# A change to a kernel

A Trainium2 kernel in raw Bass. Each change is traced through the code before it is run; then its result is given, and at the end why.

## The inputs

From the reference program:

~~~python
kernel_name = 'mk_xattn_ffn_d2_seqx_r8_c4bdf8'
~~~

The reference program's inputs, by name, type and shape:

~~~text
x: float32 [16, 64, 512]
ctx_4096: float32 [16, 64, 512]
mask_BxSxS2_ff0: float32 [16, 64, 64]
L0_xattn_wq: float32 [512, 4096]
L0_xattn_wk: float32 [512, 1024]
L0_xattn_wv: float32 [512, 1024]
L0_xattn_wo: float32 [4096, 512]
L0_ffn_w_gate: float32 [1376, 512]
L0_ffn_w_up: float32 [1376, 512]
L0_ffn_w_down: float32 [512, 1376]
L1_xattn_Wq: float32 [512, 4096]
L1_xattn_Wk: float32 [512, 1024]
L1_xattn_Wv: float32 [512, 1024]
L1_xattn_Wo: float32 [4096, 512]
L1_xattn_q_norm_w: float32 [128]
L1_xattn_k_norm_w: float32 [128]
L1_ffn_gamma: float32 [512]
L1_ffn_beta: float32 [512]
L1_ffn_w1: float32 [512, 512]
L1_ffn_b1: float32 [512]
L1_ffn_w3: float32 [512, 512]
L1_ffn_b3: float32 [512]
~~~

## The kernel

This version passes the check below. Parts that the changes do not touch are left out, as marked.

~~~python
from contextlib import ExitStack
import concourse.bass as bass
from concourse import mybir
F32 = mybir.dt.float32
F32R = mybir.dt.float32r
BF16 = mybir.dt.bfloat16
I32 = mybir.dt.int32
ACT = mybir.ActivationFunctionType
ALU = mybir.AluOpType
AX = mybir.AxisListType
P = 128
NB, S, DM = 16, 64, 512
TOK = NB * S
NT = TOK // P
KT = DM // P
HD = 128
NQ, NKV = 32, 8
GROUP = NQ // NKV
BANK = 512
HALF = TOK // BANK
# ... lines 21 to 25 left out
ROUND = 1.5 * 2.0 ** 23
QMAX = 127.0
class Count:
    def __init__(self, sem, per=0, credit=0):
        self.sem, self.per, self.credit = sem, per, credit
    def start(self, eng):
        eng.sem_inc(self.sem, self.credit)
    def need(self, eng, it, n):
        assert n + self.credit > 0
        eng.wait_ge(self.sem, it * self.per + (self.credit + n))
class Chain:
    def __init__(self, eng, sem, per=0):
        self.eng, self.sem, self.per, self.n = eng, sem, per, 0
    def step(self, ins, it=0):
# ... lines 40 to 44 left out
def split_product(eng, out, terms, first=True, last=True):
    n = 0
    for lhs_hi, lhs_lo, rhs_hi, rhs_lo in terms:
        for a, b in ((lhs_hi, rhs_hi), (lhs_lo, rhs_hi), (lhs_hi, rhs_lo)):
            ins = eng.matmul(out, a, b, start=(first and n == 0), stop=(last and n == 3 * len(terms) - 1))
# ... lines 50 to 62 left out
def need(eng, sem, n):
    if n > 0:
        eng.wait_ge(sem, n)
# ... lines 66 to 112 left out
def load_inputs(nc, st, x, q_norm, k_norm, rope_cos, rope_sin, rope_cos_rows, rope_sin_rows):
    with ExitStack() as ctx:
# ... lines 115 to 125 left out
        def _(eng):
# ... lines 127 to 129 left out
            eng.affine_select(out=st.ident[:], in_=st.ident[:], compare_op=ALU.not_equal, fill=1.0,
                              base=0, pattern=[[-1, P]], channel_multiplier=1).then_inc(consts, 1)
# ... lines 132 to 149 left out
def rsqrt(chain, eng, v, y, t, it=0):
    chain.step(eng.tensor_scalar(y.bitcast(I32), v.bitcast(I32), -0.5, RSQRT_SEED, ALU.mult, ALU.add), it)
    for n in range(3):
        chain.step(eng.tensor_tensor(t, y, y, ALU.mult), it)
        chain.step(eng.scalar_tensor_tensor(t, t, -0.5, v, ALU.mult, ALU.mult), it)
        last = eng.scalar_tensor_tensor(y, t, 1.5, y, ALU.add, ALU.mult)
# ... lines 156 to 158 left out
def norm_columns(nc, st, tag, weights, together=False, ctx_t=None):
    with ExitStack() as ctx:
        def sb(name, shape, dt=F32):
            return ctx.enter_context(nc.sbuf_tensor(f"{tag}_{name}", shape, dt))
# ... lines 163 to 167 left out
        xn_done, turned, rounded, drained = (st.sem(f"{tag}_{n}") for n in ("xn", "turned", "rounded", "drained"))
        if ctx_t is not None:
            stage = sb("stage", [P, KT, TOK])
            ctx_landed = [st.sem(f"{tag}_ctx_landed{k}") for k in range(KT)]
# ... lines 172 to 200 left out
        def _(eng):
            chain = Chain(eng, chained)
            def lower(t):
                eng.wait_ge(rounded, t + 1)
                eng.tensor_tensor(dest(st.kv_lo, t), src(t), raw(dest(st.kv_hi, t)), ALU.subtract).then_inc(drained, 1)
            for t in range(NT):
                ins = eng.bn_aggr(agg[:, t], st.stats[:, t])
# ... lines 208 to 210 left out
            def normalise(t):
                if t >= 2:
                    eng.wait_ge(turned, t - 1)
                eng.tensor_scalar(xn[:, t % 2], st.x[:, t], agg[:, t, 0:1], rstd[:, t:t + 1],
                                  ALU.subtract, ALU.mult).then_inc(xn_done, 1)
# ... lines 216 to 224 left out
        def _(eng):
            def round_columns(t):
                eng.wait_ge(turned, t + 1)
                eng.activation(dest(st.kv_hi, t), src(t), ACT.Copy).then_inc(rounded, 1)
            def round_ctx(k):
                eng.wait_ge(ctx_landed[k], 16)
                eng.activation(ctx_dest(st.kv_hi, k), ctx_src(k), ACT.Copy).then_inc(ctx_rounded, 1)
# ... lines 232 to 238 left out
        def _(eng):
            for t in range(NT):
                eng.wait_ge(xn_done, t + 1)
                if t >= 4:
                    eng.wait_ge(drained, t - 3)
                for k in range(KT):
                    last = eng.transpose(cols[t % 4][:, k * P:(k + 1) * P], xn[:, t % 2, k * P:(k + 1) * P],
# ... lines 246 to 260 stand in the diff
        def on_keys(name, shape, dt=F32):
            return scope.enter_context(nc.sbuf_tensor(f"{tag}_{name}", shape, dt, side="right"))
        self.y = on_keys("y", [P, NT, DM])
        self.w_raw = on_keys("w_raw", [P, 2, KT, DM])
        self.w_t, self.x_t = on_keys("w_t", [P, 2, KT, DM], BF16), on_keys("x_t", [P, self.RING, KT, P], BF16)
        self.diag, self.w_row = on_keys("diag", [P, 2, KT, P]), on_keys("w_row", [P, 2, DM])
        self.rows = {name: on_keys(name, [P, DM]) for name in self.row_sources}
        self.w_top, self.w_scale, self.w_inv = (sb(n, [P, 2, KT]) for n in ("w_top", "w_scale", "w_inv"))
        self.agg = sb("agg", [P, NT, 2])
        self.var, self.rstd, self.tmp, self.shift = (sb(n, [P, NT]) for n in ("var", "rstd", "tmp", "shift"))
# ... lines 271 to 305 stand in the diff
        for o in range(KT):
            eng.tensor_scalar(self.w_raw[:, l, o], self.w_raw[:, l, o], self.w_inv[:, l, o:o + 1], ROUND, ALU.mult, ALU.add)\
               .then_inc(self.w_lined, 1)
# ... lines 309 to 320 stand in the diff
        for o in range(KT):
            last = eng.matmul(self.proj[job % 4][:, o * P:(o + 1) * P], self.st.ones[:], self.diag[:, l, o],
                              start=True, stop=True)
# ... lines 324 to 342 stand in the diff
                                     ALU.mult, ALU.add))
        chain.step(rsqrt(chain, eng, self.var[:, some], self.rstd[:, some], self.tmp[:, some]))
# ... lines 345 to 351 stand in the diff
        if t == 0:
            eng.wait_ge(self.rows_landed, 64)
        eng.wait_ge(self.normed, t + 1)
        eng.tensor_tensor(self.y[:, t], self.y[:, t], self.rows["gamma"][:], ALU.mult).then_inc(self.weighted, 1)
    def base(self, eng, t):
        eng.wait_ge(self.normed, t + 1)
        eng.tensor_tensor(self.st.x[:, t], self.st.x[:, t], self.rows["b3"][:], ALU.add).then_inc(self.based, 1)
    def find_scale(self, eng, chain, n):
        l, t = self.ITEMS[n]
        if l == 0:
            eng.wait_ge(self.weighted, t + 1)
            if t == 0:
                eng.wait_ge(self.rows_landed, 64)
            chain.step(eng.tensor_tensor(self.y[:, t], self.y[:, t], self.rows["beta"][:], ALU.add))
        else:
            eng.wait_ge(self.gelued, t + 1)
        one = slice(n, n + 1)
        chain.step(eng.tensor_reduce(self.top[:, one], self.y[:, t], AX.X, ALU.max, apply_absolute_value=True))
        chain.step(eng.tensor_scalar(self.scale[:, one], self.top[:, one], 1.0 / QMAX, 1e-8, ALU.mult, ALU.max))
        eng.reciprocal(self.inv[:, one], self.scale[:, one]).then_inc(self.inverted, 1)
    def round(self, eng, n):
        l, t = self.ITEMS[n]
        eng.wait_ge(self.inverted, n + 1)
# ... lines 375 to 396 stand in the diff
                              start=(k == 0), stop=(k == KT - 1))
        last.then_inc(self.proj_full, 1)
    def dequant(self, eng, n):
# ... lines 400 to 411 stand in the diff
        eng.wait_ge(self.biased, t + 1)
# ... lines 413 to 421 stand in the diff
    TKH = NBH * KL // BANK
    SJ = TJ = TKH
    UNITS = 4 * NKV
    w_hi, w_lo, w_split = weights.hi, weights.lo, weights.split
    def filling(g, n):
# ... lines 427 to 439 left out
    proj_job, turn_job, att_job, turned_by = {}, {}, {}, {}
    def number(*what):
        proj_job[what] = len(proj_job)
        if what[0] in ("kv", "q"):
            turn_job[what] = len(turn_job)
# ... lines 445 to 454 left out
    for u in range(UNITS):
        g, n = divmod(u, 4)
        for i, what in enumerate(filling(g, n)):
            number(*what)
            if i == 0 and not rope and u + 1 < UNITS:
                number("sum", u + 1)
        if u + 2 < UNITS:
            number("q", u + 2, 0), number("q", u + 2, 1)
        for i in range(TJ):
# ... lines 464 to 487 stand in the diff
    with ExitStack() as ctx:
        def sb(name, shape, dt=F32):
            return ctx.enter_context(nc.sbuf_tensor(f"{tag}_{name}", shape, dt))
        def sem(name):
            return st.sem(f"{tag}_{name}")
# ... lines 493 to 508 left out
        proj = [ctx.enter_context(nc.psum_tensor(f"{tag}_proj{i}", [P, BANK], F32)) for i in range(4)]
        sco = [ctx.enter_context(nc.psum_tensor(f"{tag}_sco{i}", [P, BANK], F32)) for i in range(2)]
        att = [ctx.enter_context(nc.psum_tensor(f"{tag}_att{i}", [P, BANK], F32)) for i in range(2)]
        proj_full, proj_drained = sem("proj_full"), sem("proj_drained")
# ... lines 513 to 516 left out
        inverted, normed, v_copied = sem("inverted"), sem("normed"), sem("v_copied")
# ... lines 518 to 533 left out
        def key_bank(g, h, i):
            return sco[(SJ * key_unit(g, h) + i) % 2]
        def att_bank(*what):
            return att[att_job[what] % 2]
        def att_room(*what):
            before = att_job[what] - 2
            kind = att_kind[before] if before >= 0 else None
# ... lines 541 to 555 stand in the diff
        def _(eng):
            if rope:
                for g in range(2):
                    eng.dma_start(mask_sb[64 * g:64 * g + 64], mask.rearrange("b q k -> q b k")).then_inc(mask_landed, 16)
            for n in range(RAW_SLOTS, len(weights.turns)):
# ... lines 561 to 563 left out
            if tail:
                eng.wait_ge(proj_full, proj_job["q", UNITS - 1, 1] + 1)
# ... lines 566 to 568 left out
        def _(eng):
            def kv_job(g, h, j):
# ... lines 571 to 580 left out
                last.then_inc(proj_full, 1)
            def q_job(u, a):
# ... lines 583 to 586 left out
                split_product(eng, proj[job % 4][:], [
                    (heads(w_hi[:, chunk])[:, k], heads(w_lo[:, chunk])[:, k], x_cols(st.kv_hi, k, h), x_cols(st.kv_lo, k, h))
                    for k in range(KT)]).then_inc(proj_full, 1)
            def q_sums(u):
# ... lines 591 to 600 left out
                last.then_inc(proj_full, 1)
            def turn_keys(g, h):
                need(eng, sco_drained, SJ * key_unit(g, h))
# ... lines 604 to 612 left out
            def scores(u):
                g, h = u // 4, u % 4 // 2
                if rope:
                    eng.wait_ge(rotated, turn_job["q", u, 1] + 1)
                else:
                    eng.wait_ge(proj_drained, proj_job["q", u, 1] + 1)
                eng.wait_ge(keys_copied, TKH * (2 * g + h + 1))
                for i in range(SJ):
                    job = u * SJ + i
                    need(eng, sco_drained, job - 1)
                    for c in range(NBH // SJ):
                        b = NBH // SJ * i + c
                        key, cols = slice((NBH * h + b) * KL, (NBH * h + b + 1) * KL), slice(c * KL, (c + 1) * KL)
                        if rope:
                            for a in range(2):
                                last = eng.matmul(sco[job % 2][S * a:S * a + S, cols], q_cols[:, u % 4, b, a, :],
                                                  k_cols[:, key], start=True, stop=True)
                        else:
                            last = eng.matmul(sco[job % 2][:, cols], q_cols[:, u % 4, b, :, :], k_cols[:, key],
                                              start=True, stop=True)
                    last.then_inc(sco_full, 1)
            def turn(u):
                flat = probs[:, u % 2].rearrange("p b k -> p (b k)")
                eng.wait_ge(normed, u + 1)
                for i in range(TJ):
                    turned, out = att_room("turn", u, i)
                    need(eng, turned_copied, turned)
                    need(eng, out_drained, out)
                    if i:
                        eng.wait_ge(normed_late, u + 1)
                    bank = att_bank("turn", u, i)
                    for c in range(4):
                        last = eng.transpose(bank[:, c * P:(c + 1) * P], flat[:, (4 * i + c) * P:(4 * i + c + 1) * P],
                                             st.ident[:])
                    last.then_inc(att_full, 1)
            def weigh(u):
                g, h = u // 4, u % 4 // 2
                room = [att_room("out", u, i) for i in range(2)]
                eng.wait_ge(v_copied, KVH * (2 * g + h + 1))
                if rope:
                    eng.wait_ge(turned_copied, max(turned_by["turn", u, 0] + 1, room[0][0], room[1][0]))
                    need(eng, out_drained, max(room[0][1], room[1][1]))
# ... lines 655 to 663 left out
                for i in range(2):
                    eng.wait_ge(turned_copied, max(turned_by["turn", u, i] + 1, room[i][0]))
                    need(eng, out_drained, room[i][1])
# ... lines 667 to 671 left out
            def project(g, h, t, p):
                job = proj_job["out", g, h, t]
                eng.wait_ge(w_split, weights.ready(g, C_O + 2 * p + 1))
                eng.wait_ge(out_drained, 2 * (4 * g + 2 * h + p + 1))
                if p == 0:
                    room(eng, job)
                last = split_product(eng, proj[job % 4][:], [
                    (o_hi[:, a, 2 * t:2 * t + 2, :], o_lo[:, a, 2 * t:2 * t + 2, :], w_hi[:, C_O + a], w_lo[:, C_O + a])
                    for a in (2 * p, 2 * p + 1)], first=(p == 0), last=(p == 1))
                if p == 1:
                    last.then_inc(proj_full, 1)
# ... lines 683 to 689 left out
            def fill_rest(work):
                for i, what in enumerate(work[1:]):
                    if what[0] == "kv":
                        kv_job(*what[1:])
                        continue
                    if i:
                        project(*what[1:], 0)
                    project(*what[1:], 1)
# ... lines 698 to 708 left out
            for u in range(UNITS - 2):
                scores(u)
                work = filling(*divmod(u, 4))
# ... lines 712 to 715 left out
                turn(u)
                q_job(u + 2, 1)
                if keys_after(u):
                    turn_keys(*keys_after(u))
                weigh(u)
            u, g = UNITS - 2, NKV - 1
            scores(u)
# ... lines 723 to 735 stand in the diff
                weigh(u + 1)
# ... lines 737 to 759 stand in the diff
            def rope_k(g, h, j):
                what = "kv", g, h, j
                job, r, half = proj_job[what], turn_job[what], HD // 2
                bank = proj[job % 4][:].rearrange("p (b w d) -> p b w d", b=2, w=2)
                a, b = (t[:, r % 2, 0:2 * HD].rearrange("p (b d) -> p b d", b=2) for t in (turn_a, turn_b))
                eng.wait_ge(v_copied, KVH * (2 * g + h) + j + 1)
                need(eng, rotated, r - 1)
                eng.tensor_tensor(a, bank[:, :, 0], st.rope_cos_rows[:].unsqueeze(1).broadcast_to([P, 2, HD]), ALU.mult)
                for src, dst in ((half, 0), (0, half)):
                    sin = st.rope_sin_rows[:, dst:dst + half].unsqueeze(1).broadcast_to([P, 2, half])
                    last = eng.tensor_tensor(b[:, :, dst:dst + half], bank[:, :, 0, src:src + half], sin, ALU.mult)
                last.then_inc(proj_drained, 1)
            def rope_q(u, i):
# ... lines 773 to 775 left out
                eng.wait_ge(proj_full, job + 1)
                need(eng, rotated, r - 1)
                eng.tensor_tensor(a, bank, st.rope_cos[:].unsqueeze(1).broadcast_to([P, NBH, S]), ALU.mult)
                for src, dst in ((64, 0), (0, 64)):
                    sin = st.rope_sin[src:src + 64].unsqueeze(1).broadcast_to([64, NBH, S])
                    last = eng.tensor_tensor(b[dst:dst + 64], bank[src:src + 64], sin, ALU.mult)
                last.then_inc(proj_drained, 1)
            def take_k(g, h, j):
# ... lines 784 to 786 left out
                eng.tensor_copy(k_rows[:, 2 * j:2 * j + 2], bank[:, :, 0]).then_inc(proj_drained, 1)
                if j % 2 == 1:
                    i = j // 2
                    eng.tensor_reduce(k_sum[:, 4 * i:4 * i + 4], k_squares[:, i], AX.X, ALU.add).then_inc(k_summed, 1)
# ... lines 791 to 794 left out
            def take_q(u, a):
# ... lines 796 to 799 left out
                eng.tensor_copy(q_cols[:, u % 4, :, a, :], proj[job % 4][:].rearrange("p (b s) -> p b s", s=S))\
                   .then_inc(proj_drained, 1)
            def q_means(u):
# ... lines 803 to 805 left out
                eng.wait_ge(proj_full, job + 1)
                eng.tensor_scalar(q_mean[:, u % 2], proj[job % 4][:, 0:NBH], 1.0 / HD, RMS_EPS, ALU.mult, ALU.add)\
                   .then_inc(proj_drained, 1)
            def q_refine(u):
                if rope:
                    return
                eng.wait_ge(proj_drained, proj_job["sum", u] + 1)
                chain.step(rsqrt(chain, eng, q_mean[:, u % 2], q_rms[:, u % 2], q_tmp[:, u % 2]))
            def scale_scores(u):
                h = u % 4 // 2
                if not rope:
                    for i in range(SJ):
                        job, n = u * SJ + i, NBH // SJ
                        eng.wait_ge(sco_full, job + 1)
                        ins = eng.tensor_reduce(top[:, u % 2, n * i:n * (i + 1)],
# ... lines 821 to 827 left out
                eng.scalar_tensor_tensor(probs[:, u % 2], bank, SM_SCALE, mask_sb[:, NBH * h:NBH * (h + 1)],
                                         ALU.mult, ALU.add).then_inc(sco_drained, 1)
# ... lines 830 to 834 left out
            def add_up(u):
                if rope:
                    eng.wait_ge(expd, u + 1)
                    chain.step(eng.tensor_reduce(total[:, u % 2], probs[:, u % 2], AX.X, ALU.add))
                    eng.reciprocal(total[:, u % 2], total[:, u % 2]).then_inc(inverted, 1)
                    return
                eng.wait_ge(sco_drained, SJ * (u + 1))
                eng.reciprocal(total[:, u % 2], total[:, u % 2]).then_inc(inverted, 1)
                eng.wait_ge(inverted, u + 1)
                half = probs[:, u % 2, NBH // 2:]
                eng.tensor_tensor(half, half, total[:, u % 2, NBH // 2:].unsqueeze(2)
                                  .broadcast_to([P, NBH // 2, KL]), ALU.mult).then_inc(normed_late, 1)
            def out_low(u):
                for i in range(2):
                    eng.wait_ge(out_rounded, 2 * u + i + 1)
                    bank = att_bank("out", u, i)[:].rearrange("p (b g s) -> p b g s", g=2, s=S)
                    eng.tensor_tensor(o_slice(o_lo, u, i), bank, raw(o_slice(o_hi, u, i)), ALU.subtract)\
                       .then_inc(out_drained, 1)
            def add_out(g, h, t):
                job, row = proj_job["out", g, h, t], 4 * h + t
# ... lines 855 to 861 stand in the diff
                        eng.bn_stats(st.stats[:, row], st.x[:, row]).then_inc(st.stats_done, 1)
            def take(what):
                if what[0] == "out":
                    add_out(*what[1:])
                elif rope:
# ... lines 867 to 878 left out
            for u in range(UNITS - 2):
                work = filling(*divmod(u, 4))
# ... lines 881 to 886 left out
                if len(work) > 1:
                    take(work[-1])
                q_refine(u + 1)
                take_q(u + 2, 0)
                take_q(u + 2, 1)
                out_low(u)
            u, g = UNITS - 2, NKV - 1
# ... lines 894 to 903 stand in the diff
                out_low(u)
                add_up(u + 1)
                out_low(u + 1)
# ... lines 907 to 939 stand in the diff
                if g == NKV:
                    return
                for chunk in chunks:
                    weights.round_chunk(eng, weights.turn_of[g, chunk])
            def copy_v(g, h, j):
                job, half, pair = proj_job["kv", g, h, j], 2 * g + h, tile_of(h, j)
                bank = proj[job % 4][:].rearrange("p (b w d) -> p b w d", b=2, w=2)
                eng.wait_ge(proj_full, job + 1)
# ... lines 948 to 951 left out
                eng.activation(v_rows[:, pair:pair + 2], bank[:, :, 1], ACT.Copy).then_inc(v_copied, 1)
            def square_q(u, a):
# ... lines 954 to 956 left out
                eng.wait_ge(proj_full, job + 1)
                eng.activation(squares[:, u % 2, :, a, :], proj[job % 4][:].rearrange("p (b s) -> p b s", s=S), ACT.Square)\
                   .then_inc(q_squared, 1)
            def copy_keys(g, h):
                for i in range(TKH):
                    eng.wait_ge(keys_full, TKH * (2 * g + h) + i + 1)
                    part = slice((TKH * h + i) * BANK, (TKH * h + i + 1) * BANK)
                    eng.activation(k_cols[:, part], key_bank(g, h, i)[:], ACT.Copy,
                                   scale=1.0 if rope else st.qk_norm[:, 0:1]).then_inc(keys_copied, 1)
            def exponentials(u):
# ... lines 967 to 971 left out
                for b in range(NBH):
                    i, c = b // (NBH // SJ), b % (NBH // SJ)
                    one = slice(b, b + 1)
                    ins = eng.activation(probs[:, u % 2, b], sco[(u * SJ + i) % 2][:, c * KL:(c + 1) * KL], ACT.Exp,
                                         bias=low[:, u % 2, one], scale=q_rms[:, u % 2, one],
                                         accum_out=total[:, u % 2, one])
                    if c == NBH // SJ - 1:
                        ins.then_inc(sco_drained, 1)
            def copy_turned(u):
                for i in range(TJ):
                    slot = u % 2 if rope else i
                    eng.wait_ge(att_full, att_job["turn", u, i] + 1)
                    eng.activation(probs_t[:, slot], att_bank("turn", u, i)[:], ACT.Copy).then_inc(turned_copied, 1)
            def round_out(u):
                for i in range(2):
                    eng.wait_ge(att_full, att_job["out", u, i] + 1)
                    bank = att_bank("out", u, i)[:].rearrange("p (b g s) -> p b g s", g=2, s=S)
                    if i == 0:
                        g, h = u // 4, u % 4 // 2
                        done = (g, 0) if h == 1 else (g - 1, 1)
                        if done[0] >= 0:
                            eng.wait_ge(proj_full, proj_job["out", *done, 3] + 1)
                    eng.activation(o_slice(o_hi, u, i), bank, ACT.Copy).then_inc(out_rounded, 1)
# ... lines 995 to 1018 left out
            u = UNITS - 2
            exponentials(u)
            copy_turned(u)
            exponentials(u + 1)
            round_out(u)
            if not tail:
# ... lines 1025 to 1061 stand in the diff
                if g == NKV:
                    return
                for chunk in chunks:
                    weights.split_chunk(eng, weights.turn_of[g, chunk])
            def rotate(*what):
                if not rope:
                    return
                r = turn_job[what]
                eng.wait_ge(proj_drained, proj_job[what] + 1)
# ... lines 1071 to 1078 left out
                eng.tensor_tensor(dst, a, b, ALU.add).then_inc(rotated, 1)
# ... lines 1080 to 1087 left out
            def normalise(u):
                eng.wait_ge(inverted, u + 1)
                n = NBH if rope else NBH // 2
                eng.tensor_tensor(probs[:, u % 2, 0:n], probs[:, u % 2, 0:n],
                                  total[:, u % 2, 0:n].unsqueeze(2).broadcast_to([P, n, KL]), ALU.mult)\
                   .then_inc(normed, 1)
# ... lines 1094 to 1099 left out
            for u in range(UNITS - 2):
                g, n = divmod(u, 4)
                work = [what for what in filling(g, n) if what[0] == "kv"]
# ... lines 1103 to 1117 left out
                    split_w(g, C_O, C_O + 1)
                rotate("q", u + 2, 1)
                if n == 0:
                    split_w(g, C_O + 2, C_O + 3)
            normalise(UNITS - 2)
# ... lines 1123 to 1152 stand in the diff
class FfnWeights:
    def __init__(self, nc, st, scope, tag, w_gate_t, w_up_t, w_down_t):
        self.raw = scope.enter_context(nc.sbuf_tensor(f"{tag}_w_raw", [P, 3, KT * P], F32))
        self.gu_hi, self.gu_lo = (scope.enter_context(nc.sbuf_tensor(f"{tag}_gu_{n}", [P, 2, 2, KT, P], F32R))
                                  for n in ("hi", "lo"))
# ... lines 1158 to 1193 left out
def int_ffn(nc, st, tag, weights):
    QBITS = 128.0
    PAIRS = 2 * HALF
    with ExitStack() as ctx:
        def sb(name, shape, dt=F32):
            return ctx.enter_context(nc.sbuf_tensor(f"{tag}_{name}", shape, dt))
# ... lines 1200 to 1203 left out
        banks = [ctx.enter_context(nc.psum_tensor(f"{tag}_bank{i}", [P, BANK], F32)) for i in range(8)]
# ... lines 1205 to 1208 left out
        pair_drained = count("pair_drained", HALF, PAIRS)
# ... lines 1210 to 1246 left out
        def _(eng):
            def body(c, sub, m, m_next):
# ... lines 1249 to 1252 left out
                for h in range(HALF):
                    pair_full.need(eng, c, h + 1)
                    pair_drained.need(eng, c, h + 1 - HALF)
# ... lines 1256 to 1286 left out
        def _(eng):
# ... lines 1288 to 1290 left out
            def body(c, sub, m, m_next):
                chain.n = 0
                def multiply(h):
                    gated.need(eng, c, h + 1)
                    clipped.need(eng, c, h + 1 - HALF)
                    eng.tensor_tensor(val[:m, h], banks[4 * sub + 2 * h + 1][:m], act[:m, h], ALU.mult)\
                       .then_inc(pair_drained.sem, 1)
# ... lines 1298 to 1346 left out
def build(nc, a, out):
    st = State()
    with ExitStack() as ctx:
        st.sem = lambda name: ctx.enter_context(nc.semaphore(name))
        def sb(name, shape, dt=F32):
            return ctx.enter_context(nc.sbuf_tensor(name, shape, dt))
        st.x = sb("x_rows", [P, NT, DM])
        st.ident, st.ones = sb("ident", [P, P]), sb("ones", [P, P])
        st.qk_norm = sb("qk_norm", [P, 1])
        st.stats = sb("stats", [P, NT, 6])
        st.stats_done = st.sem("stats_done")
# ... lines 1358 to 1362 left out
        with columns_scope("kv0", 2 * TOK) as scope:
            st.rope_cos, st.rope_sin = (scope.enter_context(nc.sbuf_tensor(n, [P, S], F32)) for n in ("rope_cos", "rope_sin"))
            st.rope_cos_rows, st.rope_sin_rows = (
                scope.enter_context(nc.sbuf_tensor(n, [P, HD], F32)) for n in ("rope_cos_rows", "rope_sin_rows"))
# ... lines 1367 to 1395 left out
    for name, given, turn in LAYOUT:
# ... lines 1397 to 1412 left out
~~~

## The check

Each version is built for the chip and then run in the instruction-level simulator with its race detector on. The run must end, and the outputs must be finite and agree with the reference within bounds. A version can fail by a data race, a semaphore race, a deadlock, NaN or inf, wrong values, a read of memory that it has not written, or a refusal by the build. The simulator fills memory that was never written with NaN and refuses most reads of bytes that still belong to an earlier tile.

## Change 1, to the kernel above

~~~diff
--- before.py
+++ after.py
@@ -246,15 +246,18 @@
                                          st.ident[:])
                 last.then_inc(turned, 1)
 class QuantFfn:
-    ITEMS = [(l, HALF * 2 * h + t) for h in range(HALF) for l in range(2) for t in range(HALF * 2)]
+    ITEMS = [(l, t) for l in range(2) for t in range(NT)]
+    FLIPS = [("w", 0, k) for k in range(KT)] + [("x", n) for n in range(7)] + [("w", 1, k) for k in range(KT)] + [
+        ("x", n) for n in range(7, 16)]
     RING = 4
+    LATE = (13, 15)
     def __init__(self, nc, st, scope, tag, gamma, beta, w1, b1, w3, b3, out):
         def sb(name, shape, dt=F32):
             return scope.enter_context(nc.sbuf_tensor(f"{tag}_{name}", shape, dt))
         def sem(name):
             return st.sem(f"{tag}_{name}")
         self.st = st
-        self.at = {item: n for n, item in enumerate(self.ITEMS)}
+        self.flip_of = {what: n for n, what in enumerate(self.FLIPS)}
         self.weights = [w.rearrange("(o p) i -> p o i", p=P) for w in (w1, w3)]
         self.row_sources = {"gamma": gamma, "beta": beta, "b1": b1, "b3": b3}
         self.out_rows = out.rearrange("b s d -> (b s) d").rearrange("(t p) d -> p t d", p=P)
@@ -271,35 +274,38 @@
         self.top, self.scale, self.inv = (sb(n, [P, len(self.ITEMS)]) for n in ("top", "scale", "inv"))
         self.rows_landed, self.out_landed = sem("rows_landed"), sem("out_landed")
         self.w_landed = [sem(f"w_landed{l}") for l in range(2)]
-        self.w_inverted, self.w_lined, self.w_copied = (sem(f"w_{n}") for n in ("inverted", "lined", "copied"))
-        self.diag_done, self.w_rowed = sem("diag_done"), sem("w_rowed")
+        self.w_inverted, self.w_lined = sem("w_inverted"), sem("w_lined")
+        self.diag_done = sem("diag_done")
         self.stats_taken, self.scaled, self.normed = sem("stats_taken"), sem("scaled"), sem("normed")
         self.weighted, self.inverted, self.lined = sem("weighted"), sem("inverted"), sem("lined")
-        self.x_turned, self.x_copied = sem("x_turned"), sem("x_copied")
-        self.biased, self.gelued, self.based, self.summed = sem("biased"), sem("gelued"), sem("based"), sem("summed")
-    def share(self, banks, job_of, room, proj_full, proj_drained, drained):
+        self.flipped, self.copied = sem("flipped"), sem("copied")
+        self.biased, self.gelued, self.based = sem("biased"), sem("gelued"), sem("based")
+        self.summed = [sem("summed"), sem("summed_late")]
+    def share(self, banks, job_of, room, proj_full, proj_drained):
         self.proj, self.turned = banks
-        self.job_of, self.room, self.proj_full, self.proj_drained, self.drained = job_of, room, proj_full, proj_drained, drained
+        self.job_of, self.room, self.proj_full, self.proj_drained = job_of, room, proj_full, proj_drained
     def load(self, eng):
         eng.dma_start(self.w_raw[:, 0], self.weights[0]).then_inc(self.w_landed[0], 16)
         for name, row in self.rows.items():
             eng.dma_start(row[:], self.row_sources[name].partition_broadcast(P)).then_inc(self.rows_landed, 16)
         eng.dma_start(self.w_raw[:, 1], self.weights[1]).then_inc(self.w_landed[1], 16)
     def store(self, eng):
-        stored = 0
-        for l, t in self.ITEMS:
-            if l == 1:
-                stored += 1
-                eng.wait_ge(self.summed, stored)
-                eng.dma_start(self.out_rows[:, t], self.st.x[:, t]).then_inc(self.out_landed, 16)
+        stored = [0, 0]
+        for n in range(NT, 2 * NT):
+            t, late = self.ITEMS[n][1], int(n in self.LATE)
+            stored[late] += 1
+            eng.wait_ge(self.summed[late], stored[late])
+            eng.dma_start(self.out_rows[:, t], self.st.x[:, t]).then_inc(self.out_landed, 16)
         eng.wait_ge(self.out_landed, 16 * NT)
     def scale_weights(self, eng, chain, l):
         eng.wait_ge(self.w_landed[l], 16)
         chain.step(eng.tensor_reduce(self.w_top[:, l], self.w_raw[:, l], AX.X, ALU.max, apply_absolute_value=True))
         chain.step(eng.tensor_scalar(self.w_scale[:, l], self.w_top[:, l], 1.0 / QMAX, 1e-8, ALU.mult, ALU.max))
         eng.reciprocal(self.w_inv[:, l], self.w_scale[:, l]).then_inc(self.w_inverted, 1)
+    def spread_scales(self, eng, l):
+        eng.wait_ge(self.w_inverted, l + 1)
         for o in range(KT):
-            ins = eng.tensor_scalar(self.diag[:, l, o], self.st.ident[:], self.w_scale[:, l, o:o + 1], None, ALU.mult)
+            ins = eng.activation(self.diag[:, l, o], self.st.ident[:], ACT.Copy, scale=self.w_scale[:, l, o:o + 1])
         ins.then_inc(self.diag_done, 1)
     def round_weights(self, eng, l):
         eng.wait_ge(self.w_inverted, l + 1)
@@ -309,12 +315,13 @@
     def turn_weights(self, eng, l):
         eng.wait_ge(self.w_lined, KT * (l + 1))
         for k in range(KT):
-            job = self.job_of["w", l, k]
-            self.room(eng, job)
+            flip = self.flip_of["w", l, k]
+            need(eng, self.copied, flip - 1)
             for o in range(KT):
-                last = eng.transpose(self.proj[job % 4][:, o * P:(o + 1) * P], self.w_raw[:, l, o, k * P:(k + 1) * P],
+                last = eng.transpose(self.turned[flip % 2][:, o * P:(o + 1) * P], self.w_raw[:, l, o, k * P:(k + 1) * P],
                                      self.st.ident[:])
-            last.then_inc(self.proj_full, 1)
+            last.then_inc(self.flipped, 1)
+    def spread_weight_row(self, eng, l):
         job = self.job_of["row", l]
         eng.wait_ge(self.diag_done, l + 1)
         self.room(eng, job)
@@ -324,19 +331,19 @@
         last.then_inc(self.proj_full, 1)
     def copy_weights(self, eng, l):
         for k in range(KT):
-            job = self.job_of["w", l, k]
-            eng.wait_ge(self.proj_full, job + 1)
-            eng.activation(self.w_t[:, l, k], self.proj[job % 4][:], ACT.Copy, bias=-ROUND).then_inc(self.w_copied, 1)
+            flip = self.flip_of["w", l, k]
+            eng.wait_ge(self.flipped, flip + 1)
+            eng.activation(self.w_t[:, l, k], self.turned[flip % 2][:], ACT.Copy, bias=-ROUND).then_inc(self.copied, 1)
     def copy_weight_row(self, eng, l):
         job = self.job_of["row", l]
         eng.wait_ge(self.proj_full, job + 1)
         eng.tensor_copy(self.w_row[:, l], self.proj[job % 4][:]).then_inc(self.proj_drained, 1)
     def take_stats(self, eng, t):
         eng.bn_stats(self.st.stats[:, t], self.st.x[:, t]).then_inc(self.stats_taken, 1)
-    def scale_rows(self, eng, chain, pair):
-        some = slice(2 * pair, 2 * pair + 2)
-        eng.wait_ge(self.stats_taken, 2 * pair + 2)
-        for t in range(2 * pair, 2 * pair + 2):
+    def scale_rows(self, eng, chain, h):
+        some = slice(4 * h, 4 * h + 4)
+        eng.wait_ge(self.stats_taken, 4 * h + 4)
+        for t in range(4 * h, 4 * h + 4):
             ins = eng.bn_aggr(self.agg[:, t], self.st.stats[:, t])
         chain.step(ins)
         chain.step(eng.tensor_scalar(self.var[:, some], self.agg[:, some, 1], 1.0 + LN_EPS, LN_EPS * LN_EPS,
@@ -345,7 +352,7 @@
         eng.scalar_tensor_tensor(self.shift[:, some], self.agg[:, some, 0], -1.0, self.rstd[:, some], ALU.mult, ALU.mult)\
            .then_inc(self.scaled, 1)
     def normalise(self, eng, t):
-        eng.wait_ge(self.scaled, t // 2 + 1)
+        eng.wait_ge(self.scaled, t // 4 + 1)
         eng.activation(self.y[:, t], self.st.x[:, t], ACT.Identity, bias=self.shift[:, t:t + 1],
                        scale=self.rstd[:, t:t + 1]).then_inc(self.normed, 1)
     def weigh(self, eng, t):
@@ -375,22 +382,24 @@
         eng.activation(self.y[:, t], self.y[:, t], ACT.Copy, scale=self.inv[:, n:n + 1], bias=ROUND).then_inc(self.lined, 1)
     def turn(self, eng, n):
         l, t = self.ITEMS[n]
+        flip = self.flip_of["x", n]
         eng.wait_ge(self.lined, n + 1)
-        need(eng, self.x_copied, n - 1)
+        need(eng, self.copied, flip - 1)
         for k in range(KT):
-            last = eng.transpose(self.turned[n % 2][:, k * P:(k + 1) * P], self.y[:, t, k * P:(k + 1) * P], self.st.ident[:])
-        last.then_inc(self.x_turned, 1)
+            last = eng.transpose(self.turned[flip % 2][:, k * P:(k + 1) * P], self.y[:, t, k * P:(k + 1) * P],
+                                 self.st.ident[:])
+        last.then_inc(self.flipped, 1)
     def copy(self, eng, n):
-        eng.wait_ge(self.x_turned, n + 1)
+        flip = self.flip_of["x", n]
+        eng.wait_ge(self.flipped, flip + 1)
         if n >= self.RING:
             eng.wait_ge(self.proj_full, self.job_of["x", n - self.RING] + 1)
-        eng.activation(self.x_t[:, n % self.RING].rearrange("p k n -> p (k n)"), self.turned[n % 2][:], ACT.Copy, bias=-ROUND)\
-           .then_inc(self.x_copied, 1)
+        eng.activation(self.x_t[:, n % self.RING].rearrange("p k n -> p (k n)"), self.turned[flip % 2][:], ACT.Copy, bias=-ROUND)\
+           .then_inc(self.copied, 1)
     def multiply(self, eng, n):
         l, t = self.ITEMS[n]
         job = self.job_of["x", n]
-        eng.wait_ge(self.w_copied, KT * (l + 1))
-        eng.wait_ge(self.x_copied, n + 1)
+        eng.wait_ge(self.copied, max(self.flip_of["x", n], self.flip_of["w", l, KT - 1]) + 1)
         self.room(eng, job)
         for k in range(KT):
             last = eng.matmul(self.proj[job % 4][:], self.x_t[:, n % self.RING, k], self.w_t[:, l, k],
@@ -400,12 +409,12 @@
         l, t = self.ITEMS[n]
         job = self.job_of["x", n]
         eng.wait_ge(self.proj_full, job + 1)
-        eng.wait_ge(self.proj_drained, self.drained(self.job_of["row", l]))
+        eng.wait_ge(self.proj_drained, self.job_of["row", l] + 1)
         eng.scalar_tensor_tensor(self.y[:, t], self.proj[job % 4][:], self.scale[:, n:n + 1], self.w_row[:, l],
                                  ALU.mult, ALU.mult).then_inc(self.proj_drained, 1)
     def bias(self, eng, n):
         l, t = self.ITEMS[n]
-        eng.wait_ge(self.proj_drained, self.drained(self.job_of["x", n]))
+        eng.wait_ge(self.proj_drained, self.job_of["x", n] + 1)
         eng.tensor_tensor(self.y[:, t], self.y[:, t], self.rows["b1"][:], ALU.add).then_inc(self.biased, 1)
     def gelu(self, eng, n):
         l, t = self.ITEMS[n]
@@ -413,9 +422,10 @@
         eng.activation(self.y[:, t], self.y[:, t], ACT.Gelu).then_inc(self.gelued, 1)
     def finish(self, eng, n):
         l, t = self.ITEMS[n]
-        eng.wait_ge(self.proj_drained, self.drained(self.job_of["x", n]))
+        eng.wait_ge(self.proj_drained, self.job_of["x", n] + 1)
         eng.wait_ge(self.based, t + 1)
-        eng.tensor_tensor(self.st.x[:, t], self.st.x[:, t], self.y[:, t], ALU.add).then_inc(self.summed, 1)
+        eng.tensor_tensor(self.st.x[:, t], self.st.x[:, t], self.y[:, t], ALU.add)\
+           .then_inc(self.summed[int(n in self.LATE)], 1)
 def attention(nc, st, tag, rope, weights, mask=None, tail=None):
     KL = S if rope else 2 * S
     KVH = NBH * KL // (2 * P)
@@ -464,24 +474,16 @@
             number_att("turn", u, i)
         for i in range(2):
             number_att("out", u, i)
+    for t in range(4):
+        if tail and t == 0:
+            number("row", 0)
+        number("out", NKV - 1, 1, t)
     if tail:
-        for k in range(KT):
-            number("w", 0, k)
-        number("row", 0)
-    for t in range(4):
-        number("out", NKV - 1, 1, t)
-        if tail:
-            number("x", t)
-    if tail:
-        for k in range(KT):
-            number("w", 1, k)
-        number("row", 1)
-        for n in range(4, len(tail.ITEMS)):
+        for n in range(len(tail.ITEMS)):
+            if n == 6:
+                number("row", 1)
             number("x", n)
     att_kind = list(att_job)
-    proj_kind = list(proj_job)
-    def drained(job):
-        return sum(what[0] != "w" for what in proj_kind[:job + 1])
     def keys_after(u):
         g, n = divmod(u, 4)
         return (g, 1) if n == 1 else (g + 1, 0) if n == 3 and g + 1 < NKV else None
@@ -541,15 +543,9 @@
             turned = turned_by[kind] + 1 if kind in turned_by else 0
             return turned, (2 * kind[1] + kind[2] + 1 if kind and kind[0] == "out" else 0)
         def room(eng, job):
-            if job < 4:
-                return
-            before = proj_kind[job - 4]
-            if before[0] == "w":
-                eng.wait_ge(tail.w_copied, KT * before[1] + before[2] + 1)
-            else:
-                eng.wait_ge(proj_drained, drained(job - 4))
+            need(eng, proj_drained, job - 3)
         if tail:
-            tail.share((proj, sco), proj_job, room, proj_full, proj_drained, drained)
+            tail.share((proj, sco), proj_job, room, proj_full, proj_drained)
         def tile_of(h, j):
             return KVH * 2 * h + 2 * j
         @block.sync
@@ -723,13 +719,13 @@
             work = filling(g, 2)
             fill_first(work)
             q_sums(u + 1)
-            fill_rest(work[:3])
-            scores(u + 1)
-            turn(u)
-            for p in range(2):
-                project(g, 0, 3, p)
-            weigh(u)
             if not tail:
+                fill_rest(work[:3])
+                scores(u + 1)
+                turn(u)
+                for p in range(2):
+                    project(g, 0, 3, p)
+                weigh(u)
                 for t in range(4):
                     project(g, 1, t, 0)
                 turn(u + 1)
@@ -737,23 +733,40 @@
                 for t in range(4):
                     project(g, 1, t, 1)
                 return
-            tail.turn_weights(eng, 0)
+            fill_rest(work[:2])
+            scores(u + 1)
+            for p in range(2):
+                project(g, 0, 2, p)
+            turn(u)
+            for p in range(2):
+                project(g, 0, 3, p)
+            weigh(u)
+            project(g, 1, 0, 0)
+            project(g, 1, 1, 0)
             turn(u + 1)
             weigh(u + 1)
             eng.wait_ge(sco_drained, SJ * UNITS)
+            tail.turn_weights(eng, 0)
+            tail.spread_weight_row(eng, 0)
+            project(g, 1, 0, 1)
+            project(g, 1, 1, 1)
+            for p in range(2):
+                project(g, 1, 2, p)
             tail.turn(eng, 0)
-            for t in range(4):
-                for p in range(2):
-                    project(g, 1, t, p)
-                if t < 3:
-                    tail.turn(eng, t + 1)
-                tail.multiply(eng, t)
-            tail.turn_weights(eng, 1)
-            tail.turn(eng, 4)
-            for n in range(4, len(tail.ITEMS)):
-                if n + 1 < len(tail.ITEMS):
-                    tail.turn(eng, n + 1)
+            tail.turn(eng, 1)
+            for p in range(2):
+                project(g, 1, 3, p)
+            tail.multiply(eng, 0)
+            tail.multiply(eng, 1)
+            tail.turn(eng, 2)
+            tail.turn(eng, 3)
+            for n in range(2, len(tail.ITEMS)):
                 tail.multiply(eng, n)
+                if n + 2 == 7:
+                    tail.turn_weights(eng, 1)
+                    tail.spread_weight_row(eng, 1)
+                if n + 2 < len(tail.ITEMS):
+                    tail.turn(eng, n + 2)
         @block.vector
         def _(eng):
             chain = Chain(eng, chained)
@@ -855,7 +868,7 @@
                 eng.wait_ge(proj_full, job + 1)
                 eng.tensor_tensor(st.x[:, row], proj[job % 4][:], st.x[:, row], ALU.add).then_inc(proj_drained, 1)
                 if g == NKV - 1:
-                    eng.wait_ge(proj_drained, drained(job))
+                    eng.wait_ge(proj_drained, job + 1)
                     if tail:
                         tail.take_stats(eng, row)
                     else:
@@ -894,10 +907,10 @@
             scale_scores(u)
             add_out(g, 0, 0)
             q_means(u + 1)
-            add_out(g, 0, 1)
-            add_up(u)
-            q_refine(u + 1)
             if not tail:
+                add_out(g, 0, 1)
+                add_up(u)
+                q_refine(u + 1)
                 add_out(g, 0, 2)
                 scale_scores(u + 1)
                 add_out(g, 0, 3)
@@ -907,33 +920,38 @@
                 for t in range(4):
                     add_out(g, 1, t)
                 return
+            add_up(u)
+            q_refine(u + 1)
+            add_out(g, 0, 1)
+            scale_scores(u + 1)
             tail.scale_weights(eng, chain, 0)
+            add_up(u + 1)
+            out_low(u)
+            add_out(g, 0, 2)
+            add_out(g, 0, 3)
             tail.scale_rows(eng, chain, 0)
-            add_out(g, 0, 2)
-            scale_scores(u + 1)
-            add_out(g, 0, 3)
-            tail.scale_rows(eng, chain, 1)
-            out_low(u)
-            add_up(u + 1)
+            out_low(u + 1)
             tail.copy_weight_row(eng, 0)
             tail.find_scale(eng, chain, 0)
+            add_out(g, 1, 0)
+            add_out(g, 1, 1)
             tail.find_scale(eng, chain, 1)
-            out_low(u + 1)
-            tail.scale_weights(eng, chain, 1)
+            add_out(g, 1, 2)
+            add_out(g, 1, 3)
+            tail.scale_rows(eng, chain, 1)
             tail.find_scale(eng, chain, 2)
             tail.find_scale(eng, chain, 3)
-            for t in range(4):
-                add_out(g, 1, t)
-                tail.dequant(eng, t)
-                if t % 2 == 1:
-                    tail.scale_rows(eng, chain, 2 + t // 2)
-            tail.copy_weight_row(eng, 1)
-            AHEAD = 3
-            for n in range(4, len(tail.ITEMS) + AHEAD):
+            tail.dequant(eng, 0)
+            tail.dequant(eng, 1)
+            tail.scale_weights(eng, chain, 1)
+            for n in range(4, len(tail.ITEMS) + 2):
                 if n < len(tail.ITEMS):
                     tail.find_scale(eng, chain, n)
-                if n - AHEAD >= 4:
-                    tail.dequant(eng, n - AHEAD)
+                if n - 2 == 6:
+                    tail.copy_weight_row(eng, 1)
+                tail.dequant(eng, n - 2)
+                if n - 2 in tail.LATE:
+                    tail.finish(eng, n - 2)
         @block.scalar
         def _(eng):
             def round_w(g, *chunks):
@@ -1025,37 +1043,31 @@
                 copy_turned(u + 1)
                 round_out(u + 1)
                 return
-            tail.normalise(eng, 0)
-            tail.normalise(eng, 1)
+            tail.spread_scales(eng, 0)
+            copy_turned(u + 1)
+            round_out(u + 1)
             tail.copy_weights(eng, 0)
-            tail.normalise(eng, 2)
-            tail.normalise(eng, 3)
-            copy_turned(u + 1)
+            for t in range(4):
+                tail.normalise(eng, t)
             tail.round(eng, 0)
-            round_out(u + 1)
             tail.round(eng, 1)
             tail.copy(eng, 0)
+            tail.copy(eng, 1)
+            for t in range(4, NT):
+                tail.normalise(eng, t)
             tail.round(eng, 2)
-            tail.copy(eng, 1)
             tail.round(eng, 3)
             tail.copy(eng, 2)
-            tail.gelu(eng, 0)
             tail.copy(eng, 3)
-            tail.normalise(eng, 4)
-            tail.normalise(eng, 5)
-            tail.gelu(eng, 1)
-            tail.gelu(eng, 2)
-            tail.normalise(eng, 6)
-            tail.normalise(eng, 7)
-            tail.gelu(eng, 3)
-            tail.copy_weights(eng, 1)
-            tail.round(eng, 4)
             for n in range(4, len(tail.ITEMS)):
-                if n + 1 < len(tail.ITEMS):
-                    tail.round(eng, n + 1)
+                tail.round(eng, n)
+                if n - 4 < NT:
+                    tail.gelu(eng, n - 4)
+                if n == 6:
+                    tail.spread_scales(eng, 1)
+                if n == 7:
+                    tail.copy_weights(eng, 1)
                 tail.copy(eng, n)
-                if n - 2 in range(8, 12):
-                    tail.gelu(eng, n - 2)
         @block.gpsimd
         def _(eng):
             def split_w(g, *chunks):
@@ -1123,30 +1135,27 @@
             if not tail:
                 normalise(UNITS - 1)
                 return
+            normalise(UNITS - 1)
             tail.round_weights(eng, 0)
-            tail.weigh(eng, 0)
-            tail.weigh(eng, 1)
-            normalise(UNITS - 1)
-            tail.weigh(eng, 2)
-            tail.weigh(eng, 3)
-            tail.round_weights(eng, 1)
+            for t in range(4):
+                tail.weigh(eng, t)
             for t in range(4):
                 tail.base(eng, t)
-            tail.bias(eng, 0)
-            tail.bias(eng, 1)
             tail.weigh(eng, 4)
             tail.weigh(eng, 5)
+            tail.bias(eng, 0)
+            tail.weigh(eng, 6)
+            tail.bias(eng, 1)
+            tail.weigh(eng, 7)
+            tail.round_weights(eng, 1)
             tail.bias(eng, 2)
             tail.bias(eng, 3)
-            tail.weigh(eng, 6)
-            tail.weigh(eng, 7)
-            for i in range(4):
-                tail.base(eng, 4 + i)
-                tail.finish(eng, 4 + i)
-            for n in range(8, 12):
+            for n in range(4, NT):
+                tail.base(eng, n)
                 tail.bias(eng, n)
-            for n in range(12, 16):
-                tail.finish(eng, n)
+            for n in range(NT, 2 * NT):
+                if n not in tail.LATE:
+                    tail.finish(eng, n)
 CF = (INTER + P - 1) // P
 WIDE = INTER // P
 REST = INTER - WIDE * P
~~~

### Trace

1. Hunks in order.
- `ITEMS` becomes all eight l=0 tiles, then all eight l=1. `FLIPS`: w0 = 0..3, x0..x6 = 4..10, w1 = 11..14, x7..x15 = 15..23. `LATE = (13, 15)`.
- `w_copied`, `x_turned`, `x_copied`, `w_rowed` give way to `flipped` and `copied`; `summed` becomes two semaphores.
- `diag` is now written by ScalarE in `spread_scales`.
- Weight transposes move from `proj` to `turned` (= `sco`). The weight row has its own PE method.
- `scale_rows` takes four tiles; `multiply`, `dequant`, `bias`, `finish` and `room` use plain counts.
- Tail jobs are renumbered. The tails of PE, VectorE, ScalarE and GpSimd are reordered.

2. Job numbers. Let out(7,0,0)=J, sum(31)=J+1, out(7,0,1..3)=J+2..J+4. Then row0=J+5, out(7,1,0..3)=J+6..J+9, x0..x5=J+10..J+15, row1=J+16, x6..x15=J+17..J+26. The PE posts `proj_full` for row0 in `spread_weight_row(eng, 0)`, then for out(7,1,0) and out(7,1,1) at p=1, then 2, 3, x0, x1 and so on. Row1 comes after `multiply(5)`. That matches the numbering.

3. VectorE posts `proj_drained`: `copy_weight_row(0)`, four `add_out`, dequant 0..5, then `if n - 2 == 6: tail.copy_weight_row(eng, 1)` before dequant 6. The same order holds, so `job + 1` is the exact count now that no "w" job is in `proj`.

4. Do the early p=0 products overwrite a live bank? out(7,1,0) waits for J+3 drained, so its bank's previous job J+2 is out. out(7,1,1) waits for J+4. Row0 then uses the bank of J+1, a different bank from both open groups, so its start flags do not clear their bits. `last=(p == 1)` closes the groups later.

5. Flip order. PE: w0, x0, x1, x2, x3, then after multiply(n) turn(n+2): x4, x5, x6, then after multiply(5) w1 and x7. ScalarE: `copy_weights(0)`, copy 0,1,2,3, loop copies 4,5,6, at n=7 `copy_weights(eng, 1)`, then copy 7. Both equal `FLIPS`. `need(eng, self.copied, flip - 1)`: flip 11 waits for 10 copies, so flip 9, the same bank, is done; flip 23 waits for 22, covering flip 21.

6. First flip against attention's use of `sco`: `eng.wait_ge(sco_drained, SJ * UNITS)` stands before `turn_weights(0)`. Unit 31's exponentials are therefore finished on both banks, and the last key banks were read before the scores that wait on `keys_copied`.

7. Could the attention end deadlock? PE scores(31) needs `sco_drained` up to 62, from exponentials(30). Project(7,0,3) needs J+1 drained, from `add_out(g,0,0)`. turn(30) needs `add_up(30)`, which comes before any VectorE wait on later PE work. VectorE then does scale_scores(31), `scale_weights(0)` (a load gated only by the last q job and what the unprinted sync lines hold), and `add_up(31)`. ScalarE reaches exponentials(31) after copy_turned(30), which turn(30) feeds. `out_low(30)` follows round_out(30), whose `proj_full` wait is on out(7,0,3), already issued. So project(7,1,0,0)'s wait for `out_drained` 62 is met.

8. Next, `spread_scales(0)` sits before `copy_turned(31)`. It needs `w_inverted` 1, posted by `scale_weights(0)` without help from weigh(31). copy_turned(31) and round_out(31) follow; `out_low(31)` gives 64, and the PE first asks for it in project(7,1,0,1), after weigh(31). Row0 needs `diag_done` 1: present.

9. New operands: ACT.Copy with a [P,1] SBUF scale, SBUF in and out, has the same form as `round`. `w_scale` was settled by `chain.step` before the reciprocal posts `w_inverted`. `st.ident` was made at the start and is ordered by the earlier chain of waits. `diag` gets all four o before the last instruction's increment; the ScalarE queue is FIFO.

10. Tiles 0..3. `scale_rows(0)` waits for `stats_taken` 4; add_out(7,0,0..3) precede it. `y` and `diag` lie in the key region, but `scaled` and `w_inverted` come after `w_landed`, itself after the last q product. round(1) needs find_scale(1), behind add_out(7,1,0) and (7,1,1); the PE finished both before `turn(0)`. turn(1) is thus reachable, then project(7,1,3) with J+6 drained (row0).

11. Would normalise(4) starve something? ScalarE does copy(0), copy(1), then waits for `scaled` 2. VectorE's `scale_rows(1)` needs project(7,1,3), issued before multiply(0). find_scale(2), find_scale(3) follow, then dequant(0), whose multiply(0) the PE issued before turn(2). No cycle. GpSimd `weigh(4)` waits for normalise(4); bias(0) for dequant(0).

12. Middle trips. PE n=4: multiply(4) waits for J+11 drained (dequant 0), turn(6) for `lined` 7. find_scale(6) follows dequant(3), whose product is older. ScalarE n=6: gelu(2) needs bias(2), after `round_weights(1)`, after `scale_weights(1)`, which follows dequant(1). PE n=5: flip 12 needs copy(6), flip 13 the first copy at ScalarE n=7. There round(7) needs find_scale(7), after dequant(4), and gelu(3) needs dequant(3) and bias(3). All are already issued.

13. Row1 needs J+13 drained (dequant 2) and `diag_done` 2, from ScalarE n=6. VectorE n=8: find_scale(8) needs gelu(0), copy_weight_row(1), dequant(6); turn(7) and multiply(6) come after row1. Satisfied.

14. Last trips. find_scale(15) needs gelu(7), ScalarE n=11; bias(7) follows dequant(7), VectorE n=9. `x_t` slot reuse is closed by the `proj_full` wait in `copy`. multiply(8) takes max(flip 16, flip 14)+1=17, covering w1.

15. Does any y tile get overwritten while read? dequant(8) writes y[0] only after `proj_full` for x8, hence after turn(8), round(8) and gelu(0).

16. Output. `summed[0]` comes from GpSimd for 8..12, 14 (6 counts); `summed[1]` from VectorE for 13, 15. `store` counts 1..5, late 1, 6, late 2. VectorE finish(13) waits for `proj_drained` and `based` 6, so base on x[5] is ordered. One engine increments each semaphore.

17. Unseen lines might still name `drained` or `w_copied`; nothing printed after the change does. Semaphores fall by one; no buffer grows.

18. Weighing: the riskiest new access is the weight transposes into the score banks, closed by `eng.wait_ge(sco_drained, SJ * UNITS)` and `need(eng, self.copied, flip - 1)`. No fault emerged, so the version is expected to pass.

Verdict before the run: it passes the check (chance of passing: 88 in 100).

### Result

The version passed the check. It also gave the right result on a Trainium2 chip.

## Why change 1 passed

A near version failed with a data race:

~~~text
PsumBankConflict: PSUM bank conflict (core 0): DVE READ(att1_proj0) and the earlier PE WRITE(att1_proj0) both use PSUM bank 0, partitions 0-31, and nothing orders them: the earlier instruction is PE instruction #9046 and engine DVE is only synchronized with PE instructions through #9040.
Prior Instruction I-14215 :  PE Matmult out=[dt.float32@att1_proj0_set:[[512, 128], [1, 512]]] in=[dt.float32r@att1_w_lo_set+4608:[[5120, 128], [1, 512]], dt.float32r@att1_o_hi_set+1536:[[2048, 128], [1, 128]]] start_tensor_calc=False stop_tensor_calc=True tile_size=(128, 128) tile_position=(0, 0)  update:S[att1_proj_full]++1
[cut]
~~~

From that version to this one:

~~~diff
--- before.py
+++ after.py
@@ -476,5 +476,5 @@
             number_att("out", u, i)
     for t in range(4):
-        if tail and t == 2:
+        if tail and t == 0:
             number("row", 0)
         number("out", NKV - 1, 1, t)
@@ -932,8 +932,8 @@
             tail.scale_rows(eng, chain, 0)
             out_low(u + 1)
+            tail.copy_weight_row(eng, 0)
             tail.find_scale(eng, chain, 0)
             add_out(g, 1, 0)
             add_out(g, 1, 1)
-            tail.copy_weight_row(eng, 0)
             tail.find_scale(eng, chain, 1)
             add_out(g, 1, 2)
~~~

The easiest place to break is the weight row's place among the `proj` jobs. The PE runs `tail.spread_weight_row(eng, 0)` before `project(g, 1, 0, 1)`, and only p=1 posts `proj_full`. The row's post therefore comes before those of out(7,1,0) and out(7,1,1).

A consumer waits for `job + 1`, so numbers must follow post order. `if tail and t == 0` gives the row J+5 and the four outputs J+6 to J+9. `copy_weight_row(eng, 0)` before `add_out(g, 1, 0)` keeps `proj_drained` in that order too.

In the near version, `t == 2` made out(7,1,0) J+5 and the row J+7, while the PE still posted the row first. That post raised `proj_full` to J+6, exactly what `add_out` for out(7,1,0) awaited.

The message fits. The PE write has `stop_tensor_calc=True` and `update:S[att1_proj_full]++1`, and offset 1536 in `o_hi` likely means a=3, t=0, the end of out(7,1,0). That half has six matmuls, so #9040 is likely the row's last and #9046 the output's last.

The rule is the code's: a shared count names a job only if posts come in job order. The Trainium skill adds that two engines on one bank and quadrant at once collide.

The trace in hindsight. The forecast was right. Steps 2 and 3 decided it: step 2 sets the row at J+5 ahead of J+6 to J+9 and matches that to the PE's posts at p=1, and step 3 matches `proj_drained`. Step 4 closes the bank reuse: out(7,1,0) waits for J+3, so J+2 is out.

Step 2's numbers before row0 rest on the left-out body of `filling`, step 7's load gate on left-out sync lines, and step 17 admits unseen names. The pass settles step 17's doubt about leftover names and shows no deadlock at the attention end.

To carry over. When a job is renumbered or moved among jobs that share one counting semaphore, compare three orders: the numbers, the producer's increments (here only at p=1), and the consumer's drains.
